# A change to a kernel

A Trainium2 kernel in raw Bass. Each change is traced through the code before it is run; then its result is given, and at the end why.

## The inputs

From the reference program:

~~~python
kernel_name = 'mk_seq_postln_d1_jaxref_r4_e3fa3f'
~~~

The reference program's inputs, by name, type and shape:

~~~text
L0_attn_x: float32 [4, 1024, 256]
L0_attn_w_wave: float32 [256, 24]
L0_attn_b_wave: float32 [24]
L0_attn_w_query: float32 [256, 128]
L0_attn_b_query: float32 [128]
L0_attn_key_weight: float32 [16]
L0_attn_w_se1: float32 [256, 64]
L0_attn_b_se1: float32 [64]
L0_attn_w_se2: float32 [64, 256]
L0_attn_b_se2: float32 [256]
L0_attn_w_out: float32 [256, 256]
L0_ffn_ln1_w: float32 [256]
L0_ffn_ln1_b: float32 [256]
L0_ffn_w_qkv: float32 [256, 768]
L0_ffn_w_proj: float32 [256, 256]
L0_ffn_ln2_w: float32 [256]
L0_ffn_ln2_b: float32 [256]
L0_ffn_gate_w: float32 [256, 8]
L0_ffn_gate_b: float32 [8]
L0_ffn_w1: float32 [8, 256, 1024]
L0_ffn_w2: float32 [8, 1024, 256]
~~~

## The kernel

This version passes the check below. Parts that the changes do not touch are left out, as marked.

~~~python
import concourse.bass as bass
from concourse import mybir
from contextlib import ExitStack
F32 = mybir.dt.float32
BF16 = mybir.dt.bfloat16
I32 = mybir.dt.int32
U16 = mybir.dt.uint16
ALU = mybir.AluOpType
ACT = mybir.ActivationFunctionType
AX = mybir.AxisListType
P = 128
B, L, C = 4, 1024, 256
TOKENS = B * L
TILES = TOKENS // P
BT = L // P
KC = C // P
# ... lines 17 to 19 left out
NW = 3 * WH + WH * POS
SE = C // 4
H, DK = 16, 16
E, HID = 8, 1024
MT = TILES + E - 1
REGION = TOKENS + P
ROW = 2 * C + 4
EPS = 1e-5
class Chain:
    def __init__(self, eng, sem, base=0):
        self.eng, self.sem, self.base, self.n = eng, sem, base, 0
# ... lines 31 to 34 left out
    def wait(self, n=None):
# ... lines 36 to 39 left out
def build(nc, io, dr):
    with ExitStack() as top:
        sems = {}
        def sem(name):
            assert name not in sems
            sems[name] = top.enter_context(nc.semaphore(name))
            return sems[name]
        def sb(ctx, name, shape, dt=F32):
            return ctx.enter_context(nc.sbuf_tensor(name, shape, dt))
        def ps(ctx, name, shape, dt=F32):
            return ctx.enter_context(nc.psum_tensor(name, shape, dt))
        ident = sb(top, "ident", [P, P])
# ... lines 52 to 69 left out
        w2 = sb(top, "w2", [P, HID // P, E, C])
        w_in = sem("experts_in")
        with ExitStack() as ctx:
            attention(nc, sem, lambda *a: sb(ctx, *a), lambda *a: ps(ctx, *a), io, dr, ident, w1, w2, w_in, proj_loads, projs_in)
        expert, at = sb(top, "expert", [1, MT], I32), sb(top, "tile_row", [1, MT], I32)
# ... lines 75 to 100 left out
def project_waves(nc, sem, sb, ps, io, ident, kw, tanhs, qk):
# ... lines 102 to 104 left out
    bias = sb("pw_bias", [P, NW])
# ... lines 106 to 108 left out
    pT = ps("pw_pT", [P, KC, L])
    pW = ps("pw_pW", [P, BT // 2, 2, C])
    w_in, x_in = sem("wave_w_in"), [sem(f"wave_x_in{i}") for i in range(2)]
    turned, evac, mm = sem("wave_x_turned"), sem("wave_xT_ready"), sem("wave_projected")
# ... lines 113 to 116 left out
    def row(a, n):
        return a.rearrange("(o n) -> o n", o=1).to_broadcast([P, n])
    with nc.Block() as block:
# ... lines 120 to 126 left out
        def _(a):
# ... lines 128 to 130 left out
            a.dma_start(bias[:, 3 * WH:NW], row(io["L0_attn_b_query"], WH * POS)).then_inc(w_in, 16)
            a.dma_start(kw[:], row(io["L0_attn_key_weight"], POS)).then_inc(w_in, 16)
            def evacuate(b):
                a.wait_ge(turned, b + 1)
                if b >= 2:
                    a.wait_ge(mm, b - 1)
                nc.scalar.copy(xT[b % 2][:, 1, :], pT[:, 1, :]).then_inc(evac, 1)
            evacuate(0)
            for b in range(B):
# ... lines 140 to 147 left out
                at = tanhs[:, b * BT:(b + 1) * BT, :, :]
                nc.scalar.activation(at[:, :, 0:3:2, :], act4[:, :, 0:3:2, :], ACT.Tanh, scale=0.5).then_inc(tanhed, 1)
                nc.scalar.activation(at[:, :, 1, :], act4[:, :, 1, :], ACT.Tanh).then_inc(tanhed, 1)
            a.wait_ge(tanhed, 2 * B)
        @block.tensor
        def _(pe):
            def turn(b):
                pe.wait_ge(x_in[b % 2], 16 * (b // 2 + 1))
                if b:
                    pe.wait_ge(evac, 2 * b)
                for k in range(KC):
                    for t in range(BT):
                        last = nc.tensor.transpose(pT[:, k, t * P:(t + 1) * P], xb[b % 2][:, t, k * P:(k + 1) * P], ident[:])
                last.then_inc(turned, 1)
            turn(0)
            pe.wait_ge(w_in, 5 * 16)
# ... lines 164 to 176 left out
        def _(dve):
            def evacuate(b):
                dve.wait_ge(turned, b + 1)
                if b >= 2:
                    dve.wait_ge(mm, b - 1)
                nc.vector.tensor_copy(xT[b % 2][:, 0, :], pT[:, 0, :]).then_inc(evac, 1)
            evacuate(0)
            dve.wait_ge(w_in, 5 * 16)
            for b in range(B):
# ... lines 186 to 190 left out
                nc.vector.tensor_tensor(pre[:].rearrange("p (s t) n -> p s t n", t=2), pW3,
                                        bias[:].unsqueeze(1).unsqueeze(1).to_broadcast([P, BT // 2, 2, NW]),
                                        ALU.add).then_inc(biased, 1)
                dve.wait_ge(silued, b + 1)
                nc.vector.tensor_tensor(prod[:].rearrange("p t (h d) -> p (t h) d", h=WH),
                                        act[:, :, 3 * WH:NW].rearrange("p t (h d) -> p t h d", h=WH),
                                        kw[:].unsqueeze(1).to_broadcast([P, BT * WH, POS]).rearrange("p (t h) d -> p t h d", h=WH),
                                        ALU.mult).then_inc(qprod, 1)
# ... lines 199 to 202 left out
def wave_normalisers(nc, sem, sb, par, tanhs, qk, dr):
# ... lines 204 to 220 left out
    consts, d, acted, asked = sem("wn_consts"), sem("wn_dve"), sem("wn_acted"), sem("wn_asked")
# ... lines 222 to 229 left out
    with nc.Block() as block:
        @block.gpsimd
        def _(pool):
            nc.gpsimd.iota(lpos[:], pattern=[[0, B], [P, BT]], base=0, channel_multiplier=1,
                           allow_small_or_imprecise_dtypes=True).then_inc(consts, 1)
            nc.gpsimd.iota(steps[:], pattern=[[1, STEPS]], base=-REACH, channel_multiplier=0,
                           allow_small_or_imprecise_dtypes=True).then_inc(consts, 1)
            nc.gpsimd.iota(ks[:], pattern=[[1, NK]], base=0, channel_multiplier=0,
                           allow_small_or_imprecise_dtypes=True).then_inc(consts, 1)
            nc.gpsimd.iota(far[:], pattern=[[-1, NK]], base=1000, channel_multiplier=0,
                           allow_small_or_imprecise_dtypes=True).then_inc(consts, 1)
        @block.vector
        def _(dve):
# ... lines 243 to 251 left out
            dve.wait_ge(consts, 4)
# ... lines 253 to 284 left out
            v.scalar_tensor_tensor(out=lnD[:], in0=Z[:], scalar=1e-8, in1=Es[:], op0=ALU.mult, op1=ALU.add).then_inc(asked, 1)
# ... lines 286 to 288 left out
        def _(a):
            a.wait_ge(asked, 1)
            nc.scalar.activation(big[:], big2[:], ACT.Exp).then_inc(acted, 1)
            nc.scalar.activation(env[:], tk[:], ACT.Exp, scale=-1.0).then_inc(acted, 1)
            a.wait_ge(asked, 2)
            nc.scalar.activation(m2[:], lnD[:], ACT.Ln).then_inc(acted, 1)
def wave_sampling(nc, sem, sb, ps, io, dr, ident, identb, par, later, later_in):
    MAGIC = 1.5 * 2.0 ** 23
    NEAR, EDGE = 2, 16
# ... lines 298 to 316 left out
    RING = 3
# ... lines 318 to 326 left out
    with ExitStack() as ctx:
# ... lines 328 to 355 left out
        with nc.Block() as block, nc.allow_non_contiguous_dma(reason="per-channel vectors"):
            @block.sync
            def _(sp):
# ... lines 359 to 365 left out
                def store(n, hq):
                    sp.wait_ge(acc_out, OUT0 + n * 2 + hq + 1)
                    sp.dma_start(outT[hq, :, bass.ds(n * (G * P), G * P)], ot[hq][:]).then_inc(ot_out[hq], 16)
# ... lines 369 to 387 left out
            def _(pool):
# ... lines 389 to 396 left out
                def unit(n, g):
                    pool.wait_ge(full, FULL0 + (n - 1) * UCH + NCH)
                    for r in range(G):
                        pool.wait_ge(kstep, KSTEP0 + (n * G + r + 1) * KSTEPS)
                        nc.gpsimd.tensor_tensor(HE[:, r, :, :, :], edges(HB[g][:], [0, QUAD], g, r), none, ALU.add).then_inc(hit_edge, 1)
                    for q in range(2):
                        pool.wait_ge(full, FULL0 + (n - 1) * UCH + NCH * (1 + QUAD * (q + 1)))
                        for r in range(G):
                            pool.wait_ge(ready, READY0 + (n * WH + QUAD * q + QUAD - 1) * G + r + 1)
                            nc.gpsimd.tensor_tensor(AE[q][:, r, :, :, :], edges(A[:], [WTOT, QUAD], g, r), none, ALU.add).then_inc(edge, 1)
# ... lines 407 to 412 left out
            def _(a):
                a.sem_inc(ready, READY0)
                a.sem_inc(acc_out, OUT0)
                def locate(n, g, r):
                    t = bass.ds(n * G + r, 1)
                    a.wait_ge(rounded, n * G + r + 1)
                    nc.scalar.activation(raw[r % 2][:, 0:width[g][r]], mrows(g, r), ACT.Identity,
                                         bias=par["mid"][:, t], scale=par["invf"][:, t]).then_inc(raw_ready, 1)
                def place(n, g, r):
                    w, t = width[g][r], bass.ds(n * G + r, 1)
                    a.wait_ge(rounded, ROUNDED0 + n * G + r + 1)
                    nc.scalar.activation(pos[r % 2][:, 0:w], step[r % 2][:, 0:w], ACT.Identity,
                                         bias=par["lpos"][:, t], scale=par["freq"][:, t]).then_inc(placed, 1)
                def exps(n, g, h):
# ... lines 427 to 429 left out
                    for r in range(G):
# ... lines 431 to 433 left out
                        nc.scalar.activation(A[:, h % QUAD, cols(g, r)], KB[g][:, cols(g, r)], ACT.Exp,
                                             bias=par["beta"][:, t, h], scale=par["alpha"][:, t, h]).then_inc(ready, 1)
# ... lines 436 to 467 left out
            def _(dve):
# ... lines 469 to 473 left out
                def steps(n, g, r, link):
                    w, k = width[g][r], n * G + r
                    t, u = bass.ds(n * G + r, 1), r % 2
                    if link == 0:
                        dve.wait_ge(raw_ready, k + 1)
                        v.tensor_scalar(step[u][:, 0:w], raw[u][:, 0:w], MAGIC, MAGIC, ALU.add, ALU.subtract).then_inc(whole, 1)
# ... lines 480 to 486 left out
                    elif link == LATER:
                        dve.wait_ge(placed, k + 1)
                        v.scalar_tensor_tensor(out=pos[u][:, 0:w], in0=pos[u][:, 0:w], scalar=par["phase"][:, t],
                                               in1=mrows(g, r), op0=ALU.add, op1=ALU.subtract).then_inc(kstep, 1)
# ... lines 491 to 501 left out
                def drain(n, g, c, h):
# ... lines 503 to 509 left out
                    else:
                        v.tensor_tensor(AT[h // QUAD][:, home(h, m[0]):home(h, m[-1]) + 1, :].rearrange("p s l -> p (s l)"),
                                        p[:, 0:len(m) * P], mask, ALU.mult).then_inc(free, 1)
# ... lines 513 to 535 left out
            def _(pe):
                pe.sem_inc(full, FULL0)
                pe.sem_inc(mm, MM0)
                def turn(n, g, h, c):
                    if c == 0 and h is None:
                        pe.wait_ge(kstep, KSTEP0 + (n + 1) * G * KSTEPS)
                    elif c == 0:
                        pe.wait_ge(ready, READY0 + (n * WH + h + 1) * G)
                    q = (c if h is None else NCH * (1 + h) + c)
                    pe.wait_ge(free, n * UCH + q + 1)
                    p, m = pA[q % RING], chunk(h, c)
                    if m[-1] >= NS:
                        if h is None:
                            pe.wait_ge(hit_edge, n * G + G)
                        else:
                            pe.wait_ge(edge, 2 * G * n + G * (h // QUAD + 1))
                    for s in m:
                        to = slice((s - m[0]) * P, (s - m[0] + 1) * P)
                        if s < NS:
                            j, r = slots[g][s]
                            at = off[g][r] + EDGE + (j - near(g, r)[0]) * P
                            hit, a = HB[g][:, at:at + P], A[:, (h or 0) % QUAD, at:at + P]
                        else:
                            hit = HE[:, s - NS, :, :, :].rearrange("p h e n -> p (h e n)")
                            a = AE[(h or 0) // QUAD][:, s - NS, :, :, :].rearrange("p h e n -> p (h e n)")
                        if h is None:
                            last = nc.tensor.transpose(p[:].bitcast(BF16)[:, to], hit, identb[:])
                        else:
                            last = nc.tensor.transpose(p[:, to], a, ident[:])
                    last.then_inc(full, 1)
                def products(n, g, hq, i):
# ... lines 567 to 577 left out
                    rs = [r for jj, r in slots[g] if jj == j]
# ... lines 579 to 606 left out
def gate_weights(sb, io):
    wse1, wse2, wout = sb("gp_wse1", [P, KC, SE]), sb("gp_wse2", [SE, KC, P]), sb("gp_wout", [P, KC, C])
    wqkv, bse1, bse2 = sb("gp_wqkv", [P, KC, 3 * C]), sb("gp_bse1", [SE, 1]), sb("gp_bse2", [P, KC])
    ln_w, ln_b = sb("gp_lnw", [P, KC]), sb("gp_lnb", [P, KC])
# ... lines 611 to 619 left out
def gate_and_project(nc, sem, sb, ps, io, dr, ident, weights, w_in):
    T = 4
    N = T * P
    CHUNKS = TOKENS // N
    PARTS = 6
    wse1, wse2, wout, wqkv, bse1, bse2, ln_w, ln_b = weights
# ... lines 626 to 628 left out
    so, res, y0, n1 = sb("gp_so", [P, T, C]), sb("gp_res", [P, T, C]), sb("gp_y0", [P, T, C]), sb("gp_n1", [P, T, C])
    st, mv = sb("gp_st", [P, T, 6]), sb("gp_mv", [P, T, 2])
    eps, power = sb("gp_eps", [P, T]), sb("gp_power", [P, T])
    seen = sb("gp_seen", [P, 1])
    ve, rs, vn, rs2 = (sb("gp_" + n, [P, T]) for n in ("ve", "rs", "vn", "rs2"))
    zT = sb("gp_zT", [P, KC, N])
# ... lines 635 to 639 left out
    o_in, x_in, ones, half = (sem("gp_" + n) for n in ("o_in", "x_in", "consts", "half_bias"))
    se1, silu1, se2, tanhed, gate, outed, silu3 = (sem("gp_" + n) for n in ("se1", "silu1", "se2", "tanh", "gated", "wout", "silu3"))
    added, stats, aggred, inv, y0d, n1d, turned, zd = (sem("gp_" + n) for n in ("added", "stats", "aggr", "rstd", "y0", "n1", "turned", "z"))
    part, hi, left, midd, lo, vd = (sem("gp_" + n) for n in ("part", "hi", "rest", "mid", "lo", "v"))
    y_out, v_out, waited = sem("gp_y_out"), sem("gp_v_out"), sem("gp_waited")
# ... lines 645 to 657 left out
    with nc.Block() as block, nc.allow_non_contiguous_dma(reason="per-channel vectors"):
        @block.sync
        def _(sp):
            def load_sums(i):
                if not isinstance(i, int) or i >= 2:
                    sp.wait_ge(se1, i)
                sp.dma_start(oT[:, bass.ds(i % 2, 1), :, :].rearrange("p o k n -> p (o k) n"), oT_d[:, :, bass.ds(i * N, N)]).then_inc(o_in, 16)
            def load_x(i):
                sp.wait_ge(added, i)
# ... lines 667 to 672 left out
            def store_v(c):
                sp.wait_ge(vd, c * 2 + 2)
                sp.dma_start(tokens(dr["v"], c), vb[:].rearrange("p t h d -> p t (h d)")).then_inc(v_out, 16)
            def chunk(i, prev):
# ... lines 677 to 684 left out
                sp.dma_start(tokens(dr["y0"], i), y0[:]).then_inc(y_out, 16)
# ... lines 686 to 706 left out
        def _(a):
            a.wait_ge(half, 1)
            def gate_in(i):
# ... lines 710 to 712 left out
                nc.scalar.activation(s1[:], p1[:], ACT.Silu, bias=bse1[:, 0:1]).then_inc(silu1, 1)
            def gate_out(i):
                if not isinstance(i, int) or i:
                    a.wait_ge(gate, i)
                for k in range(KC):
                    a.wait_ge(se2, i * KC + k + 1)
                    nc.scalar.activation(th[:, k, :], pA[:, k, :], ACT.Tanh, bias=hb2[:, k:k + 1], scale=0.5).then_inc(tanhed, 1)
            def output(i):
                a.wait_ge(outed, i + 1)
                a.wait_ge(added, i)
                nc.scalar.activation(so[:], pO[:], ACT.Silu, scale=0.5).then_inc(silu3, 1)
            def z(i):
                a.wait_ge(turned, i + 1)
                for k in range(KC):
                    nc.scalar.activation(zT[:, k, :], pA[:, k, :], ACT.Identity, bias=ln_b[:, k:k + 1],
                                         scale=ln_w[:, k:k + 1]).then_inc(zd, 1)
            def top(c, q):
# ... lines 730 to 732 left out
                a.activation(split[u][:, 0, :], pQ[q % 3][:], ACT.Copy, scale=DK ** -0.5 if q < 2 else 1.0).then_inc(hi, 1)
# ... lines 734 to 764 left out
        def _(dve):
            v = nc.vector
            dve.wait_ge(w_in, WAITS)
            v.tensor_scalar(hb2[:], bse2[:], 0.5, None, ALU.mult).then_inc(half, 1)
            def remain(c, q):
# ... lines 770 to 772 left out
                v.scalar_tensor_tensor(out=rest[u][:], in0=pQ[q % 3][:], scalar=DK ** -0.5 if q < 2 else 1.0,
                                       in1=split[u][:, 0, :], op0=ALU.mult, op1=ALU.subtract).then_inc(left, 1)
            def gate_sums(i):
# ... lines 776 to 778 left out
                v.scalar_tensor_tensor(out=gated[:], in0=th[:], scalar=1.0,
                                       in1=oT[:, bass.ds(i % 2, 1), :, :].rearrange("p o k n -> p (o k) n"), op0=ALU.add,
                                       op1=ALU.mult).then_inc(gate, 1)
            def chunk(i, prev, more):
                dve.wait_ge(silu3, i + 1)
                dve.wait_ge(x_in, i * 16 + 16)
                v.tensor_tensor(res[:], so[:], xc[:], ALU.add).then_inc(added, 1)
                dve.wait_ge(added, i + 1)
                for t in range(T):
                    v.bn_stats(st[:, t, :], res[:, t, :]).then_inc(stats, 1)
                dve.wait_ge(stats, i * T + T)
                v.tensor_copy(seen[:], st[:, T - 1, 0:1]).then_inc(waited, 1)
                for t in range(T):
                    v.bn_aggr(mv[:, t, :], st[:, t, :]).then_inc(aggred, 1)
# ... lines 793 to 795 left out
                dve.wait_ge(inv, i * INV + 2)
                if not isinstance(i, int) or i:
                    dve.wait_ge(y_out, i * 16)
                for t in range(T):
                    v.tensor_scalar(y0[:, t, :], res[:, t, :], mv[:, t, 0:1], rs[:, t:t + 1],
                                    ALU.subtract, ALU.mult).then_inc(y0d, 1)
                dve.wait_ge(inv, i * INV + INV)
                for t in range(T):
                    dve.wait_ge(y0d, i * T + t + 1)
                    v.tensor_scalar(n1[:, t, :], y0[:, t, :], rs2[:, t:t + 1], None, ALU.mult).then_inc(n1d, 1)
# ... lines 806 to 816 left out
        def _(pool):
# ... lines 818 to 822 left out
            def low(c, q):
                u = q % 2
                pool.wait_ge(midd, c * 4 + q + 1)
                g.tensor_tensor(split[u][:, 2, :], rest[u][:], split[u][:, 1, :], ALU.subtract).then_inc(lo, 1)
            def chunk(i, prev):
                c = Chain(pool, inv, i * INV)
                pool.wait_ge(aggred, i * T + T)
# ... lines 830 to 846 left out
        def _(pe):
            pe.wait_ge(w_in, WAITS)
            def parts(c, q):
                pe.wait_ge(zd, c * KC + KC)
# ... lines 851 to 873 left out
            def excite(i):
                pe.wait_ge(silu1, i + 1)
                if not isinstance(i, int) or i >= 2:
                    pe.wait_ge(zd, (i - 1) * KC)
                for k in range(KC):
                    nc.tensor.matmul(pA[:, k, :], wse2[:, k, :], s1[:], start=True, stop=True).then_inc(se2, 1)
            def chunk(i, prev, more):
# ... lines 881 to 900 left out
                pe.wait_ge(tanhed, (i + 2) * KC if more else (i + 1) * KC)
# ... lines 902 to 905 left out
                last.then_inc(turned, 1)
# ... lines 907 to 911 left out
def attention(nc, sem, sb, ps, io, dr, ident, w1, w2, w_in, later, later_in):
# ... lines 913 to 919 left out
    RING = 4
# ... lines 921 to 946 left out
    with nc.Block() as block, nc.allow_non_contiguous_dma(reason="per-channel vectors"):
# ... lines 948 to 971 left out
        def _(sp):
# ... lines 973 to 975 left out
            def load(i, u):
                b, pair = place(i, u)
                def part(d, n):
                    return d[n, bass.ds(pair * (2 * DK), 2 * DK), bass.ds(b * L, L)].rearrange("(h d) n -> d h n", d=DK)
                for n, (pq, pk) in enumerate(STACK):
                    rows = slice(n * DK, (n + 1) * DK)
                    sp.dma_start(qst[u][rows, :, :], part(dr["qs"], pq)).then_inc(ld[u], 16)
                    sp.dma_start(kst[u][rows, :, :], part(dr["ks"], pk)).then_inc(ld[u], 16)
                sp.dma_start(vst[u][:].rearrange("p t h d -> p t (h d)"),
                             dr["v"][bass.ds(b * L, L), bass.ds(pair * (4 * DK), 4 * DK)].rearrange("(t p) n -> p t n", p=P)).then_inc(v_in[u], 16)
# ... lines 986 to 997 left out
            def unit(w, i, u):
# ... lines 999 to 1002 left out
                if u % 2:
                    q, hc = u // 2, HID // P // 2
                    sp.dma_start(w1[:, q, bass.ds(i, 1), :], io["L0_ffn_w1"][bass.ds(i, 1), q * P:(q + 1) * P, :].rearrange("e p n -> p e n")).then_inc(w_in, 16)
                    sp.dma_start(w2[:, q * hc:(q + 1) * hc, bass.ds(i, 1), :],
                                 io["L0_ffn_w2"][bass.ds(i, 1), q * hc * P:(q + 1) * hc * P, :].rearrange("e (t p) n -> p t e n", p=P)).then_inc(w_in, 16)
# ... lines 1008 to 1022 left out
            sp.wait_ge(w_in, 16 * 2 * 2 * E)
# ... lines 1024 to 1045 left out
        def _(dve):
# ... lines 1047 to 1071 left out
            def normalise(w, i, u):
                dve.wait_ge(rd, w + 1)
                if u % 2 == 0:
                    dve.wait_ge(y_out[u // 2], i * 32)
                v.tensor_tensor(yn[u // 2][:, :, u % 2, :].rearrange("p t (h d) -> p t h d", h=2), pm[:, :, :, 0:DK],
                                rden[:].unsqueeze(3).to_broadcast([P, 8, 2, DK]), ALU.mult).then_inc(yd, 1)
# ... lines 1078 to 1105 left out
        def _(pe):
# ... lines 1107 to 1114 left out
            def turn_tops(w):
                pe.wait_ge(topped, w + 1)
                nc.tensor.transpose(negT, top_[:], ident[:]).then_inc(topT, 1)
# ... lines 1118 to 1129 left out
            def values(w, u, s):
# ... lines 1131 to 1133 left out
                for p in range(2):
                    for h in range(2):
                        at = (2 * p + h) * 2 * DK
# ... lines 1137 to 1177 left out
def projection_weights(sb, io):
    wp, gw, gb = sb("pg_wproj", [P, KC, C]), sb("pg_gw", [P, KC, E]), sb("pg_gb", [P, E])
    ln_w, ln_b = sb("pg_lnw", [P, KC]), sb("pg_lnb", [P, KC])
# ... lines 1181 to 1186 left out
def project_and_route(nc, sem, sb, ps, io, dr, ident, weights, w_in, expert, at):
    T = 4
    N = T * P
    CHUNKS = TOKENS // N
    INV = 2
    wp, gw, gb, ln_w, ln_b = weights
    yc, y0 = sb("pg_y", [P, T, C]), sb("pg_y0", [P, 2 * T, C])
    yT, zT = sb("pg_yT", [P, KC, N]), sb("pg_zT", [P, KC, N])
    RING = 3
# ... lines 1196 to 1203 left out
    tiles, start, base = sb("pg_tiles", [1, E]), sb("pg_start", [1, E]), sb("pg_base", [1, E])
    cum = [sb(f"pg_cum{i}", [1, E]) for i in range(2)]
    js, past, begun, owner, spot = sb("pg_js", [1, MT]), *(sb("pg_" + n, [1, MT, E]) for n in ("past", "begun", "owner", "spot"))
    exf, atf, extra, js128 = (sb("pg_" + n, [1, MT]) for n in ("exf", "atf", "extra", "js128"))
    x2, nc2 = sb("pg_x2", [P, T, C]), sb("pg_n2", [P, T, C])
    st, mv, seen = sb("pg_st", [P, T, 6]), sb("pg_mv", [P, T, 2]), sb("pg_seen", [P, 1])
    eps, power, ve, rs = (sb("pg_" + n, [P, T]) for n in ("eps", "power", "ve", "rs"))
    pY, pO, pN, pG = ps("pg_pY", [P, KC, N]), ps("pg_pO", [P, T, C]), ps("pg_pN", [P, KC, N]), ps("pg_pG", [P, T, E])
    pC = ps("pg_pC", [P, T + 1, E])
    kept, summed, numbered, hotd, counted, placed, padded, route, table = (sem("pg_" + n) for n in (
        "kept", "summed", "numbered", "hot", "counted", "placed", "padded", "route", "table"))
    sent = [sem(f"pg_sent{i}") for i in range(RING)]
    pads_sent = sem("pg_pads_sent")
    MAGIC = 1.5 * 2.0 ** 23
    y_in, consts = (sem("pg_" + n) for n in ("y_in", "consts"))
    y0_in = [sem(f"pg_y0_in{i}") for i in range(2)]
    turned, yTd, outed, added, stats, waited, aggred, inv, n2d, nT, zd, gated = (sem("pg_" + n) for n in (
        "turned", "yT", "projected", "added", "stats", "waited", "aggr", "rstd", "n2", "n2T", "zT", "gate"))
    ROUTE, PLACES, CONSTS = 5, 4, 13
    WAITS = 16 * len(weights)
    def tokens(d, i):
        return d[bass.ds(i * N, N), :].rearrange("(t p) c -> p t c", p=P)
    def skewed(eng, chunk):
        chunk(0, None, None)
        chunk(1, 0, None)
        with eng.Fori(2, CHUNKS - 1) as i:
            chunk(i, i - 1, i - 2)
        chunk(CHUNKS - 1, CHUNKS - 2, CHUNKS - 3)
        chunk(None, CHUNKS - 1, CHUNKS - 2)
        chunk(None, None, CHUNKS - 1)
    with nc.Block() as block, nc.allow_non_contiguous_dma(reason="per-channel vectors"):
        @block.sync
        def _(sp):
            def each(i, u):
                if not isinstance(i, int) or i:
                    sp.wait_ge(turned, i)
                sp.dma_start(yc[:], tokens(dr["Y"], i)).then_inc(y_in, 16)
                if not isinstance(i, int) or i >= 2:
                    sp.wait_ge(summed, i - 1)
                sp.dma_start(y0[:, u * T:(u + 1) * T, :], tokens(dr["y0"], i)).then_inc(y0_in[u], 16)
            each(0, 0)
            each(1, 1)
            with sp.Fori(1, CHUNKS // 2) as k:
# ... lines 1247 to 1249 left out
        def _(pool):
            g = nc.gpsimd
            def count(dst, pattern, base=0, channel=0):
                g.iota(dst, pattern=pattern, base=base, channel_multiplier=channel,
                       allow_small_or_imprecise_dtypes=True).then_inc(consts, 1)
            g.memset(eps[:], EPS).then_inc(consts, 1)
            g.memset(power[:], -0.5).then_inc(consts, 1)
            g.memset(ones[:], 1.0).then_inc(consts, 1)
            g.memset(padrow[:], 0.0).then_inc(consts, 1)
            pool.wait_ge(consts, 4)
            g.affine_select(out=lower[:], in_=ones[:], compare_op=ALU.is_gt, fill=0.0, base=0,
                            pattern=[[1, P]], channel_multiplier=-1).then_inc(consts, 1)
            count(back[:], [[-1, E]], base=E)
            count(next_[:], [[REGION, E]])
            count(region[:], [[REGION, E]])
            count(lane[:], [[1, 1]], channel=1)
            count(js[:], [[1, MT]])
            count(js128[:], [[P, MT]])
            count(padrow[:, 2 * C:2 * C + 1].bitcast(I32), [[1, 1]], base=TOKENS, channel=1)
            g.memset(rows[:, :, 2 * C:], 0.0).then_inc(consts, 1)
            pool.wait_ge(consts, CONSTS)
            def send(i):
# ... lines 1272 to 1274 left out
                for t in range(T):
                    pool.indirect_dma_start(out=dr["routed"], out_offset=bass.IndirectOffsetOnAxis(ap=slot[:, i * T + t:i * T + t + 1], axis=0),
                                            in_=rows[:, i % RING * T + t, :], in_offset=None).then_inc(sent[i % RING], 16)
            for i in range(CHUNKS):
                pool.wait_ge(aggred, i * T + T)
                if i:
                    pool.wait_ge(n2d, i * T)
                g.tensor_tensor(ve[:], mv[:, :, 1], eps[:], ALU.add).then_inc(inv, 1)
                pool.wait_ge(inv, i * INV + 1)
                g.tensor_tensor(rs[:], ve[:], power[:], ALU.pow).then_inc(inv, 1)
                mine_ = slice(i % RING * T, (i % RING + 1) * T)
                if i >= RING:
                    pool.wait_ge(sent[i % RING], i // RING * T * 16)
                g.tensor_tensor(rows[:, mine_, C:2 * C], x2[:], y0[:, i % 2 * T:(i % 2 + 1) * T, :], ALU.add).then_inc(summed, 1)
                for t in range(T):
                    g.iota(rows[:, i % RING * T + t, 2 * C:2 * C + 1].bitcast(I32), pattern=[[1, 1]],
# ... lines 1291 to 1296 left out
            for e in range(E):
                pool.indirect_dma_start(out=dr["routed"], out_offset=bass.IndirectOffsetOnAxis(ap=pad[:, e:e + 1], axis=0),
                                        in_=padrow[:], in_offset=None).then_inc(pads_sent, 16)
            for u in range(RING):
                pool.wait_ge(sent[u], len(range(u, CHUNKS, RING)) * T * 16)
            pool.wait_ge(pads_sent, E * 16)
        @block.scalar
        def _(a):
            def turn_out(i):
                a.wait_ge(turned, i + 1)
                if not isinstance(i, int) or i:
                    a.wait_ge(outed, i)
                a.copy(yT[:], pY[:]).then_inc(yTd, 1)
            turn_out(0)
            def chunk(i, prev, pp):
                if i is not None and not (isinstance(i, int) and i == CHUNKS - 1):
                    turn_out(i + 1)
                if prev is not None:
                    a.wait_ge(nT, prev + 1)
                    a.wait_ge(gated, prev)
                    a.wait_ge(w_in, WAITS)
                    for k in range(KC):
                        a.activation(zT[:, k, :], pN[:, k, :], ACT.Identity, bias=ln_b[:, k:k + 1],
                                     scale=ln_w[:, k:k + 1]).then_inc(zd, 1)
                if prev is not None:
                    a.wait_ge(summed, prev + 1)
                    a.wait_ge(n2d, prev * T + T)
                    a.copy(rows[:, bass.ds(prev % RING * T, T), 0:C], nc2[:]).then_inc(kept, 1)
            a.wait_ge(w_in, WAITS)
            skewed(a, chunk)
        @block.vector
        def _(dve):
            v = nc.vector
            dve.wait_ge(w_in, WAITS)
            dve.wait_ge(consts, CONSTS)
            def each_token(a):
                return a[:].unsqueeze(2).to_broadcast([P, T, E])
            def each_expert(a):
                return a[:].unsqueeze(1).to_broadcast([P, T, E])
            def route_chunk(i):
                c = Chain(dve, route, i * (ROUTE + PLACES))
                dve.wait_ge(gated, i + 1)
                c.link(v.tensor_tensor(logits[:], pG[:], each_expert(gb), ALU.add))
                c.link(v.tensor_reduce(top1[:], logits[:], AX.X, ALU.max))
                c.link(v.tensor_tensor(eq[:], logits[:], each_token(top1), ALU.is_equal))
                c.link(v.tensor_tensor(m8[:], eq[:], each_expert(back), ALU.mult))
# ... lines 1343 to 1345 left out
            def place_chunk(i, before):
                c = Chain(dve, route, i * (ROUTE + PLACES) + before)
                dve.wait_ge(counted, i + 1)
                c.link(v.tensor_tensor(place[:], pC[:, 0:T, :], each_expert(next_), ALU.add))
                c.link(v.tensor_tensor(next_[:], next_[:], pC[:, T, :], ALU.add))
                c.link(v.tensor_tensor(mine[:], place[:], hot[:], ALU.mult))
                c.link(v.reduce_sum(slotf[:], mine[:], AX.X))
                v.tensor_copy(slot[:, bass.ds(i * T, T)], slotf[:]).then_inc(placed, 1)
                assert c.n == PLACES
            def chunk(i, prev, pp):
                if i is not None:
                    dve.wait_ge(outed, i + 1)
                    dve.wait_ge(y0_in[0], (i // 2 + 1) * 16)
                    if not isinstance(i, int) or i:
                        dve.wait_ge(y0_in[1], (i + 1) // 2 * 16)
                    dve.wait_ge(summed, i)
                    if not isinstance(i, int) or i:
                        dve.wait_ge(n2d, i * T)
                    v.tensor_tensor(x2[:], pO[:], y0[:, bass.ds(i % 2 * T, T), :], ALU.add).then_inc(added, 1)
                    dve.wait_ge(added, i + 1)
                    for t in range(T):
                        v.bn_stats(st[:, t, :], x2[:, t, :]).then_inc(stats, 1)
                    dve.wait_ge(stats, i * T + T)
                    v.tensor_copy(seen[:], st[:, T - 1, 0:1]).then_inc(waited, 1)
                    for t in range(T):
                        v.bn_aggr(mv[:, t, :], st[:, t, :]).then_inc(aggred, 1)
                if i is not None:
                    dve.wait_ge(inv, i * INV + INV)
                    dve.wait_ge(nT, i)
                    dve.wait_ge(kept, i)
                    for t in range(T):
                        v.tensor_scalar(nc2[:, t, :], x2[:, t, :], mv[:, t, 0:1], rs[:, t:t + 1],
                                        ALU.subtract, ALU.mult).then_inc(n2d, 1)
# ... lines 1379 to 1382 left out
            skewed(dve, chunk)
            c = Chain(dve, table)
            dve.wait_ge(placed, CHUNKS)
            v.tensor_scalar(padf[:], next_[:], lane[:], None, ALU.add).then_inc(padded, 1)
            dve.wait_ge(padded, 1)
            v.tensor_copy(pad[:], padf[:]).then_inc(padded, 1)
            c.link(v.tensor_tensor(tiles[:], next_[0:1, :], region[0:1, :], ALU.subtract))
            c.link(v.tensor_scalar(tiles[:], tiles[:], 1.0 / P, 127.0 / P - 0.5 + 1.0 / 256, ALU.mult, ALU.add))
            c.link(v.tensor_scalar(tiles[:], tiles[:], MAGIC, MAGIC, ALU.add, ALU.subtract))
            c.link(v.tensor_copy(cum[0][:], tiles[:]))
            w, n = 0, 1
            while n < E:
                c.did(v.tensor_copy(cum[1 - w][:, 0:n], cum[w][:, 0:n]))
                c.link(v.tensor_tensor(cum[1 - w][:, n:], cum[w][:, n:], cum[w][:, :E - n], ALU.add))
                w, n = 1 - w, 2 * n
            def each_tile(a):
                return a[:].unsqueeze(1).to_broadcast([1, MT, E])
            def for_experts(a):
                return a[:].unsqueeze(2).to_broadcast([1, MT, E])
            c.link(v.tensor_tensor(start[:], cum[w][:], tiles[:], ALU.subtract))
            c.did(v.tensor_tensor(past[:], for_experts(js), each_tile(cum[w]), ALU.is_ge))
            c.link(v.tensor_tensor(begun[:], for_experts(js), each_tile(start), ALU.is_ge))
            c.link(v.tensor_scalar(start[:], start[:], -float(P), None, ALU.mult))
            c.link(v.tensor_tensor(base[:], start[:], region[0:1, :], ALU.add))
            c.did(v.tensor_tensor(owner[:], begun[:], past[:], ALU.subtract))
            c.link(v.tensor_tensor(spot[:], for_experts(js128), each_tile(base), ALU.add))
            c.link(v.tensor_tensor(spot[:], spot[:], owner[:], ALU.mult))
            c.did(v.reduce_sum(atf[:], spot[:], AX.X))
            c.did(v.reduce_sum(exf[:], past[:], AX.X))
            c.link(v.tensor_scalar(extra[:], past[:, :, E - 1], next_[0:1, E - 1:E], None, ALU.mult))
            c.link(v.tensor_tensor(atf[:], atf[:], extra[:], ALU.add))
            c.link(v.tensor_scalar(exf[:], exf[:], float(E - 1), None, ALU.min))
            c.did(v.tensor_copy(at[:], atf[:]))
            c.link(v.tensor_copy(expert[:], exf[:]))
        @block.tensor
        def _(pe):
            pe.wait_ge(w_in, WAITS)
            pe.wait_ge(consts, CONSTS)
            def turn(i):
                pe.wait_ge(y_in, i * 16 + 16)
                if not isinstance(i, int) or i:
                    pe.wait_ge(yTd, i)
                for t in range(T):
                    for k in range(KC):
                        last = nc.tensor.transpose(pY[:, k, t * P:(t + 1) * P], yc[:, t, k * P:(k + 1) * P], ident[:])
                last.then_inc(turned, 1)
            turn(0)
            def chunk(i, prev, pp):
                if i is not None:
                    pe.wait_ge(yTd, i + 1)
                    pe.wait_ge(added, i)
                    for t in range(T):
                        for k in range(KC):
                            last = nc.tensor.matmul(pO[:, t, :], yT[:, k, t * P:(t + 1) * P], wp[:, k, :],
                                                    start=(k == 0), stop=(k == KC - 1))
                    last.then_inc(outed, 1)
                if i is not None and not (isinstance(i, int) and i == CHUNKS - 1):
                    turn(i + 1)
                if prev is not None:
                    pe.wait_ge(zd, prev * KC)
                    pe.wait_ge(n2d, prev * T + T)
                    for t in range(T):
                        for k in range(KC):
                            last = nc.tensor.transpose(pN[:, k, t * P:(t + 1) * P], nc2[:, t, k * P:(k + 1) * P], ident[:])
                    last.then_inc(nT, 1)
                if pp is not None:
                    pe.wait_ge(hotd, pp + 1)
                    for t in range(T):
                        for b in range(t):
                            nc.tensor.matmul(pC[:, t, :], ones[:], hot[:, b, :], start=(b == 0), stop=False)
                        nc.tensor.matmul(pC[:, t, :], lower[:], hot[:, t, :], start=(t == 0), stop=True)
                    for t in range(T):
                        last = nc.tensor.matmul(pC[:, T, :], ones[:], hot[:, t, :], start=(t == 0), stop=(t == T - 1))
                    last.then_inc(counted, 1)
                if prev is not None:
                    pe.wait_ge(zd, prev * KC + KC)
                    if pp is not None:
                        pe.wait_ge(hotd, prev)
                    for t in range(T):
                        for k in range(KC):
                            last = nc.tensor.matmul(pG[:, t, :], zT[:, k, t * P:(t + 1) * P], gw[:, k, :],
                                                    start=(k == 0), stop=(k == KC - 1))
                    last.then_inc(gated, 1)
# ... lines 1466 to 1505 stand in the diff
            g = nc.gpsimd
            g.memset(eps[:], EPS).then_inc(consts, 1)
# ... lines 1508 to 1515 stand in the diff
                g.tensor_tensor(ve[:], mv[:, 1:2], eps[:], ALU.add).then_inc(inv, 1)
                pool.wait_ge(inv, 2 * j + 1)
                g.tensor_tensor(rs[:], ve[:], power[:], ALU.pow).then_inc(inv, 1)
                pool.wait_ge(outd, j + 1)
                pool.indirect_dma_start(out=out, out_offset=bass.IndirectOffsetOnAxis(ap=res[:, j % RES, C:C + 1].bitcast(I32), axis=0),
                                        in_=xo[:, j % OUTS, :], in_offset=None, bounds_check=TOKENS - 1,
                                        oob_is_err=False).then_inc(sent[j % 2], 16)
            for u in range(2):
                pool.wait_ge(sent[u], len(range(u, MT, 2)) * 16)
        @block.scalar
        def _(a):
# ... lines 1527 to 1607 stand in the diff
    "qs": ([3, C, TOKENS], BF16),
    "ks": ([3, C, TOKENS], BF16),
    "v": ([TOKENS, H * 2 * DK], F32),
    "Y": ([TOKENS, C], F32),
    "routed": ([E * REGION, ROW], F32),
}
_INS = ["L0_attn_x", "L0_attn_w_wave", "L0_attn_b_wave", "L0_attn_w_query", "L0_attn_b_query", "L0_attn_key_weight",
        "L0_attn_w_se1", "L0_attn_b_se1", "L0_attn_w_se2", "L0_attn_b_se2", "L0_attn_w_out",
        "L0_ffn_ln1_w", "L0_ffn_ln1_b", "L0_ffn_w_qkv", "L0_ffn_w_proj", "L0_ffn_ln2_w", "L0_ffn_ln2_b",
        "L0_ffn_gate_w", "L0_ffn_gate_b", "L0_ffn_w1", "L0_ffn_w2"]
def kernel(**inputs):
    import numpy as _np
    import concourse.bacc as _bacc
    from concourse.bass_utils import run_bass_kernel_spmd as _run
    nc = _bacc.Bacc("TRN2", target_bir_lowering=False, num_devices=1)
    arrays, io = {}, {}
    for name in _INS:
        a = _np.ascontiguousarray(inputs[name])
        arrays[f"in_{name}"] = a
        io[name] = nc.dram_tensor(f"in_{name}", list(a.shape), mybir.dt.from_np(a.dtype), kind="ExternalInput").ap()
    io["out"] = nc.dram_tensor("out_0", [B, L, C], F32, kind="ExternalOutput").ap()
    dr = {n: nc.dram_tensor(f"scratch_{n}", shape, dt, kind="Internal").ap() for n, (shape, dt) in SCRATCH.items()}
    build(nc, io, dr)
    r = _run(nc, [arrays], core_ids=[0])
    return r.results[0]["out_0"]
~~~

## The check

Each version is built for the chip and then run in the instruction-level simulator with its race detector on. The run must end, and the outputs must be finite and agree with the reference within bounds. A version can fail by a data race, a semaphore race, a deadlock, NaN or inf, wrong values, a read of memory that it has not written, or a refusal by the build. The simulator fills memory that was never written with NaN and refuses most reads of bytes that still belong to an earlier tile.

## Change 1, to the kernel above

~~~diff
--- before.py
+++ after.py
@@ -1466,40 +1466,38 @@
             skewed(pe, chunk)
 def experts(nc, sem, sb, ps, io, dr, ident, w1, w2, expert, at):
     HC = HID // P
+    Q = 32
     ln_w, ln_b = sb("ex_lnw", [P, KC]), sb("ex_lnb", [P, KC])
     RES, OUTS = 8, 4
-    z = sb("ex_z", [P, C])
+    z = [sb(f"ex_z{i}", [P, C]) for i in range(2)]
     res = sb("ex_res", [P, RES, ROW - C])
     x, xo, st, mv, seen = sb("ex_x", [P, C]), sb("ex_out", [P, OUTS, C]), sb("ex_st", [P, 6]), sb("ex_mv", [P, 2]), sb("ex_seen", [P, 1])
     eps, power, ve, rs = (sb("ex_" + n, [P, 1]) for n in ("eps", "power", "ve", "rs"))
-    zT = sb("ex_zT", [P, KC, P])
-    hs, hT = sb("ex_h", [P, HID]), sb("ex_hT", [P, HC, P])
-    pZ, pH, pT, pY = ps("ex_pZ", [P, KC, P]), ps("ex_pH", [P, HID]), ps("ex_pT", [P, HC, P]), ps("ex_pY", [P, C])
-    w_in, z_in, turned, zd, up, gelu, hturned, hTd, down, added = (sem("ex_" + n) for n in (
-        "w_in", "z_in", "turned", "zT", "up", "gelu", "h_turned", "hT", "down", "added"))
+    zT = [sb(f"ex_zT{i}", [P, KC, P]) for i in range(2)]
+    hs, hT = ([sb(f"ex_{n}{i}", [P, HC, P]) for i in range(2)] for n in ("h", "hT"))
+    pZ = [ps(f"ex_pZ{i}", [P, KC, 2 * P]) for i in range(2)]
+    pH, pY = ps("ex_pH", [P, HID]), [ps(f"ex_pY{i}", [P, 2 * C]) for i in range(2)]
+    w_in, turned, zd, up, gelu, hTd, down, added = (sem("ex_" + n) for n in (
+        "w_in", "turned", "zT", "up", "gelu", "hT", "down", "added"))
+    z_in = [sem(f"ex_z_in{i}") for i in range(2)]
     res_in, consts, stats, waited, aggred, inv, outd = (sem("ex_" + n) for n in ("res_in", "consts", "stats", "waited", "aggr", "rstd", "out"))
     sent = [sem(f"ex_sent{i}") for i in range(2)]
     out = io["out"].rearrange("b l c -> (b l) c")
-    def skewed(eng, tile):
-        tile(0, None, True)
-        tile(1, 0, True)
-        with eng.Fori(2, MT - 1) as j:
-            tile(j, j - 1, True)
-        tile(MT - 1, MT - 2, False)
-        tile(None, MT - 1, False)
     with nc.Block() as block, nc.allow_non_contiguous_dma(reason="per-channel vectors"):
         @block.sync
         def _(sp):
+            def load(j):
+                row = sp.value_load(at[0:1, j:j + 1], min_val=0, max_val=E * REGION - P)
+                if j >= 2:
+                    sp.wait_ge(turned, j - 1)
+                sp.dma_start(z[j % 2][:], dr["routed"][bass.ds(row, P), 0:C]).then_inc(z_in[j % 2], 16)
+                if j >= RES:
+                    sp.wait_ge(sent[j % 2], (j - RES) // 2 * 16 + 16)
+                sp.dma_start(res[:, j % RES, :], dr["routed"][bass.ds(row, P), C:ROW]).then_inc(res_in, 16)
+            load(0)
             sp.dma_start(ln_w[:], io["L0_ffn_ln2_w"].rearrange("(k p) -> p k", p=P)).then_inc(w_in, 16)
             sp.dma_start(ln_b[:], io["L0_ffn_ln2_b"].rearrange("(k p) -> p k", p=P)).then_inc(w_in, 16)
-            def load(j):
-                row = sp.value_load(at[0:1, bass.ds(j, 1)], min_val=0, max_val=E * REGION - P)
-                if not isinstance(j, int) or j:
-                    sp.wait_ge(turned, j)
-                sp.dma_start(z[:], dr["routed"][bass.ds(row, P), 0:C]).then_inc(z_in, 16)
-                sp.dma_start(res[:, bass.ds(j % RES, 1), :].rearrange("p o c -> p (o c)"), dr["routed"][bass.ds(row, P), C:ROW]).then_inc(res_in, 16)
-            load(0)
-            with sp.Fori(1, MT) as j:
+            for j in range(1, MT):
                 load(j)
         @block.gpsimd
         def _(pool):
@@ -1508,8 +1506,6 @@
             g.memset(power[:], -0.5).then_inc(consts, 1)
             pool.wait_ge(consts, 2)
             for j in range(MT):
-                if j >= 2:
-                    pool.wait_ge(sent[j % 2], j // 2 * 16)
                 pool.wait_ge(aggred, j + 1)
                 if j:
                     pool.wait_ge(outd, j)
@@ -1527,81 +1523,93 @@
             a.wait_ge(w_in, 32)
             def norm(j):
                 a.wait_ge(turned, j + 1)
-                a.wait_ge(up, j)
+                if j >= 2:
+                    a.wait_ge(up, j - 1)
                 for k in range(KC):
-                    a.activation(zT[:, k, :], pZ[:, k, :], ACT.Identity, bias=ln_b[:, k:k + 1], scale=ln_w[:, k:k + 1]).then_inc(zd, 1)
-            def tile(j, prev, more):
-                if j is not None:
-                    a.wait_ge(up, j + 1)
-                    a.wait_ge(hturned, j)
-                    a.activation(hs[:], pH[:], ACT.Gelu_apprx_tanh).then_inc(gelu, 1)
-                if more:
+                    a.activation(zT[j % 2][:, k, :], pZ[j % 2][:, k, 0:P], ACT.Identity, bias=ln_b[:, k:k + 1],
+                                 scale=ln_w[:, k:k + 1]).then_inc(zd, 1)
+            norm(0)
+            for j in range(MT):
+                a.wait_ge(up, j + 1)
+                if j >= 2:
+                    a.wait_ge(hTd, j - 1)
+                a.activation(hs[j % 2][:].rearrange("p c n -> p (c n)"), pH[:], ACT.Gelu_apprx_tanh).then_inc(gelu, 1)
+                if j + 1 < MT:
                     norm(j + 1)
-            norm(0)
-            skewed(a, tile)
         @block.vector
         def _(dve):
             v = nc.vector
-            def tile(j, prev, more):
-                if prev is not None:
-                    dve.wait_ge(down, prev + 1)
-                    dve.wait_ge(res_in, prev * 16 + 16)
-                    if not isinstance(prev, int) or prev:
-                        dve.wait_ge(outd, prev)
-                    v.tensor_tensor(x[:], pY[:], res[:, bass.ds(prev % RES, 1), 0:C].rearrange("p o c -> p (o c)"), ALU.add).then_inc(added, 1)
-                    dve.wait_ge(added, prev + 1)
-                    v.bn_stats(st[:], x[:]).then_inc(stats, 1)
-                    dve.wait_ge(stats, prev + 1)
-                    v.tensor_copy(seen[:], st[:, 0:1]).then_inc(waited, 1)
-                    v.bn_aggr(mv[:], st[:]).then_inc(aggred, 1)
-                if j is not None:
-                    dve.wait_ge(hturned, j + 1)
-                    if prev is not None:
-                        dve.wait_ge(down, j)
-                    v.tensor_copy(hT[:], pT[:]).then_inc(hTd, 1)
-                if prev is not None:
-                    dve.wait_ge(inv, prev * 2 + 2)
-                    v.tensor_scalar(xo[:, bass.ds(prev % OUTS, 1), :].rearrange("p o c -> p (o c)"), x[:], mv[:, 0:1], rs[:],
-                                    ALU.subtract, ALU.mult).then_inc(outd, 1)
-            skewed(dve, tile)
+            def turn_h(j, lanes):
+                u = j % 2
+                if 0 in lanes:
+                    dve.wait_ge(gelu, j + 1)
+                    if j >= 2:
+                        dve.wait_ge(down, j - 1)
+                for q in lanes:
+                    for b in range(P // Q):
+                        last = v.transpose(hT[u][b * Q:(b + 1) * Q, :, q * Q:(q + 1) * Q], hs[u][q * Q:(q + 1) * Q, :, b * Q:(b + 1) * Q])
+                if P // Q - 1 in lanes:
+                    last.then_inc(hTd, 1)
+            def add(j):
+                dve.wait_ge(down, j + 1)
+                dve.wait_ge(res_in, j * 16 + 16)
+                if j:
+                    dve.wait_ge(outd, j)
+                v.tensor_tensor(x[:], pY[j % 2][:, 0:C], res[:, j % RES, 0:C], ALU.add).then_inc(added, 1)
+                dve.wait_ge(added, j + 1)
+                v.bn_stats(st[:], x[:]).then_inc(stats, 1)
+                dve.wait_ge(stats, j + 1)
+                v.tensor_copy(seen[:], st[:, 0:1]).then_inc(waited, 1)
+                if j:
+                    dve.wait_ge(inv, j * 2)
+                v.bn_aggr(mv[:], st[:]).then_inc(aggred, 1)
+            def normalise(j):
+                dve.wait_ge(inv, j * 2 + 2)
+                if j >= OUTS:
+                    dve.wait_ge(sent[j % 2], (j - OUTS) // 2 * 16 + 16)
+                v.tensor_scalar(xo[:, j % OUTS, :], x[:], mv[:, 0:1], rs[:], ALU.subtract, ALU.mult).then_inc(outd, 1)
+            for j in range(MT + 2):
+                if j < MT:
+                    turn_h(j, range(0, 2))
+                if j >= 2:
+                    add(j - 2)
+                if j < MT:
+                    turn_h(j, range(2, 4))
+                if j >= 2:
+                    normalise(j - 2)
         @block.tensor
         def _(pe):
             def turn(j):
-                pe.wait_ge(z_in, j * 16 + 16)
-                pe.wait_ge(zd, j * KC)
+                pe.wait_ge(z_in[j % 2], j // 2 * 16 + 16)
+                if j >= 2:
+                    pe.wait_ge(zd, (j - 1) * KC)
                 for k in range(KC):
-                    last = nc.tensor.transpose(pZ[:, k, :], z[:, k * P:(k + 1) * P], ident[:])
+                    last = nc.tensor.transpose(pZ[j % 2][:, k, 0:P], z[j % 2][:, k * P:(k + 1) * P], ident[:])
                 last.then_inc(turned, 1)
             def which(j):
-                return pe.value_load(expert[0:1, bass.ds(j, 1)], min_val=0, max_val=E - 1)
-            def tile(j, prev, more):
-                if j is not None:
+                return pe.value_load(expert[0:1, j:j + 1], min_val=0, max_val=E - 1)
+            turn(0)
+            for j in range(MT + 2):
+                if j < MT:
                     e = which(j)
                     pe.wait_ge(zd, j * KC + KC)
-                    pe.wait_ge(gelu, j)
+                    if j:
+                        pe.wait_ge(gelu, j)
                     for n in range(HID // 512):
                         for k in range(KC):
-                            last = nc.tensor.matmul(pH[:, n * 512:(n + 1) * 512], zT[:, k, :],
+                            last = nc.tensor.matmul(pH[:, n * 512:(n + 1) * 512], zT[j % 2][:, k, :],
                                                     w1[:, k, bass.ds(e, 1), n * 512:(n + 1) * 512], start=(k == 0), stop=(k == KC - 1))
                     last.then_inc(up, 1)
-                if more:
+                if j + 1 < MT:
                     turn(j + 1)
-                if prev is not None:
-                    e = which(prev)
-                    pe.wait_ge(hTd, prev + 1)
-                    if j is None or not isinstance(j, int) or prev:
-                        pe.wait_ge(added, prev)
+                if j >= 2:
+                    e = which(j - 2)
+                    pe.wait_ge(hTd, j - 1)
+                    if j >= 4:
+                        pe.wait_ge(added, j - 3)
                     for c in range(HC):
-                        last = nc.tensor.matmul(pY[:], hT[:, c, :], w2[:, c, bass.ds(e, 1), :], start=(c == 0), stop=(c == HC - 1))
+                        last = nc.tensor.matmul(pY[j % 2][:, 0:C], hT[j % 2][:, c, :], w2[:, c, bass.ds(e, 1), :], start=(c == 0), stop=(c == HC - 1))
                     last.then_inc(down, 1)
-                if j is not None:
-                    pe.wait_ge(gelu, j + 1)
-                    pe.wait_ge(hTd, j)
-                    for c in range(HC):
-                        last = nc.tensor.transpose(pT[:, c, :], hs[:, c * P:(c + 1) * P], ident[:])
-                    last.then_inc(hturned, 1)
-            turn(0)
-            skewed(pe, tile)
 SCRATCH = {
     "outT": ([C, TOKENS], F32),
     "y0": ([TOKENS, C], F32),
~~~

### Trace

1. The diff in order, all in `experts`. MT = 32 + 8 - 1 = 39.
   - Allocations: `z`, `zT`, `hs`, `hT`, `pZ`, `pY` become pairs; `pT` and `hturned` go; `z_in` becomes a pair; `Q = 32`. `skewed` goes.
   - SP: unrolled `load(j)` with new waits on `turned` and `sent`; load 0 comes before the ln loads.
   - Pool: the wait on `sent[j % 2]` before each tile is removed.
   - ScalarE: `norm` waits `up >= j - 1`; Gelu waits `hTd >= j - 1`.
   - VectorE: 32×32 transposes replace the PE transposes and the PSUM copy; `add` and `normalise` run two tiles late, with waits on `inv` and `sent`.
   - PE: `up(j)`, `turn(j+1)`, `down(j-2)`.

2. Space. PSUM: each `pZ` is 2·256·4 = 2 KiB, one bank. `pH` is 4 KiB, two banks. Each `pY` is 512·4 = 2 KiB, one bank. That makes six banks of eight, and each half of a pair owns a whole bank. SBUF: the new `hs` and `hT` take 16 KiB instead of 8, and `z` and `zT` add 2 KiB. If `w1` is fp32 like `w2`, the two hold 128 KiB, and the expert buffers come to about 34 KiB. That is far below 208 KiB.

3. Ring `z`. `load(j)` waits `turned >= j - 1`, so tiles 0..j-2 are turned. At j=2 the value is 1, meaning tile 0 has left `z[0]`. PE waits `z_in[j % 2] >= j // 2 * 16 + 16`: j=0 gives 16, j=2 gives 32, j=38 gives 320, and even tiles 0..38 are 20 loads, 320. Load j+2 starts only after `turned` for tile j, itself after the wait on load j. Each `z_in` therefore has one DMA in flight.

4. `pZ` and `zT`. `turn(j)` waits `zd >= (j - 1) * KC`: at j=2 that is 2, both activations of tile 0, the last readers of `pZ[0]`. `norm(j)` waits `up >= j - 1`: at j=2 that is 1, so `up(0)` has read `zT[0]`. PE writing `pZ[1]` while ScalarE reads `pZ[0]` involves different banks, so no bank conflict arises. Both transposes of a tile write 128 columns each at offsets 0 and 256; nothing accumulates there.

5. `pH`. Up(j) waits `gelu >= j` for j > 0, so Gelu(j-1) has finished reading. Gelu(j) waits `up >= j + 1`. Each 512-column half is one bank with its own `start` at k=0.

6. `hs` and `hT`. Gelu(2) waits `hTd >= 1`, so tile 0's transposes have read `hs[0]`. `turn_h(j)` waits `gelu >= j + 1` and, at j=2, `down >= 1`, so `hT[0]` has been consumed by down(0). These waits stand only under `0 in lanes`, but the second call for the same j is later on the same engine, and both counts only grow. Closed.

7. Is one increment for sixteen transposes enough? `last.then_inc(hTd, 1)` runs in the second call, on lane 3, block 3. The Trainium skill's PSUM page states that VectorE's queue is strict FIFO. The VectorE page's DRAIN section has the next op start after the pipe empties, unless it is not held. That leaves a thin overlap at starts, yet the last instruction still finishes behind the earlier ones on that pipeline. Every transpose of the tile precedes it. All sources are ScalarE output already awaited, so no transpose reads another's result.

8. Values of the transposes. Source `hs[u][q*32.., :, b*32..]` is [32, 8, 32]; the destination has the same shape at partitions b*32 and columns q*32. Each 32×32 block yields `hT[b*32+j, c, q*32+i] = hs[q*32+i, c, b*32+j]`. Over q and b all of 128×8×128 is written. The matmul needs hidden index on partitions and tokens along columns, which `hT[:, c, :]` gives. Both operands are SBUF fp32; VectorE does 32-blocks into SBUF. The page names no dtype bar for four-byte elements. There is only one SBUF input, so the quadrant hang rule does not apply.

9. `pY`. At PE trip j, down(j-2) waits `hTd >= j - 1`, meaning tile j-2. For j=4 it waits `added >= 1`, so add(0) has released `pY[0]`. At j=40 it waits 37, covering tile 36, same slot as tile 38. `add(j)` waits `down >= j + 1`. VectorE may read one pair member while PE writes the other bank.

10. Statistics. `add(j)` waits `outd >= j` before writing `x`, and `inv >= 2j` before overwriting `mv`; pool's read of `mv` for j-1 bears count 2j-1. Pool writes `rs` for j only after `outd >= j`. `normalise(j)` waits `inv >= 2j + 2`. `st` is read after `stats >= j + 1`.

11. Pool's removed wait protected `xo` and, through order, `res`. New cover: `normalise(j)` waits `sent[j % 2] >= (j - 4) // 2 * 16 + 16`. At j=4 that is 16 (send 0), at j=5 `sent[1]` 16 (send 1), at j=38 288, being even sends 0..34. Slot j%4 is thus free. `load(j)` for `res` at j=8 waits 16, send 0; at j=38 waits 256, even sends 0..30. Add(j-8) is earlier still than its send.

12. Can different sends meet those `sent` waits? Send 2 may be issued before send 0 ends, since normalise(2) has no wait. Then `sent[0] >= 16` at normalise(4) has two outstanding DMAs on one semaphore. The DMA page warns that such a count can fill from the later DMA on silicon, so the old wait gave stricter protection. For the checker, the printed passing code holds a like case: `res_in` had load j+1's DMA issued after only `turned >= j + 1`, while VectorE waited `res_in >= 16(j+1)`. Both DMAs were in flight there on one queue, and that version passed. Here both sends come from the gpsimd queue, indirect. The analogy is good but not proof; this stays the main doubt.

13. Concurrent indirect writes to `out`: before, sends j and j-1 already overlapped in flight. Tokens are distinct; pad rows exceed the bound.

14. `res_in` after: several loads on one queue and one semaphore, still the old kind.

15. Deadlock. VectorE trip j needs gelu(j) and down(j-2). Down(j-2) is at PE trip j behind up(j) and turn(j+1), needing hTd(j-2) from VectorE trip j-2. Gelu(j) needs hTd(j-2) as well. Turn(j+1) needs the `z` load of load(j+1), which may stand behind send(j-8); normalise(j-8) is at VectorE trip j-6. Normalise(j-2) needs send(j-6), already issuable. Last trips j=39, 40 do down(37), down(38), add and normalise of 37, 38; pool reaches `outd >= 39`. No cycle.

16. Registers: 39 and 78 unrolled `value_load` calls have short lives, and Bacc allocates registers. No printed limit is broken.

17. Weighing: every ring closes with real counts, shapes and banks fit, and no cycle exists. The riskiest new access is the reuse of `xo[:, j % OUTS, :]`, closed by `dve.wait_ge(sent[j % 2], (j - OUTS) // 2 * 16 + 16)`, with the two-in-flight count as the remaining chance of a semaphore race. A pass is forecast.

Verdict before the run: it passes the check (chance of passing: 63 in 100).

### Result

The version failed with a semaphore race.

~~~text
SemaphoreRace: Pool (I-12761) increments semaphore 238:ex_sent0 from 16 to 32 and is not ordered after SP (I-19198)'s wait for it >= 16, which can be met by Pool (I-12743) (incremented it to 16) and also by this update: on hardware the wait may pass after either.
~~~

## Trying a fix

Step 12 found it: send 2 lifts `ex_sent0` from 16 to 32 unordered after send 0, so SP's wait for 16 in `load(8)` is ambiguous, as is `normalise(4)`'s. Restoring Pool's removed wait just before the send orders each pair for every waiter.

~~~diff
--- before.py
+++ after.py
@@ -1514,4 +1514,6 @@
                 g.tensor_tensor(rs[:], ve[:], power[:], ALU.pow).then_inc(inv, 1)
                 pool.wait_ge(outd, j + 1)
+                if j >= 2:
+                    pool.wait_ge(sent[j % 2], j // 2 * 16)
                 pool.indirect_dma_start(out=out, out_offset=bass.IndirectOffsetOnAxis(ap=res[:, j % RES, C:C + 1].bitcast(I32), axis=0),
                                         in_=xo[:, j % OUTS, :], in_offset=None, bounds_check=TOKENS - 1,
~~~

Send 2 now follows `sent[0] >= 16`, and send 38 follows 304, the nineteen earlier even sends. Every later increment is thus ordered after those that SP's and VectorE's waits count. Pool waits only for sends already issued, so no cycle arises, and no space is added. What remains is a hidden fault: the single `hTd` increment, the 3-D transposes, or `res_in`, whose several loads share one SP queue as before. A pass is likelier than not. Chance of passing: 77 in 100.

The patched version passed the check.

The pass confirms that ordering each send after the earlier one on its semaphore removes the race; the patched version was not run on a chip. The patch cures the fault by putting back a wait that the change took out, now just before the send. It gives up the overlap of sends j and j-2. One `sent` semaphore per `xo` slot is another place to mend, not tried.

## Why change 1 failed

An increment that a wait does not count is safe if it is ordered after the wait or after the increments counted. Before the change, Pool's own wait gave that order, and neither SP nor VectorE waited on `sent`.

By the Trainium skill's page on DMA, each engine posts its +1 independently, so on a chip parts of sends 0 and 2 could together make the 16, and `normalise(4)` could overwrite `xo` slot 0 while an engine still reads it for send 0 (not run). SP's wait in `load(8)` could pass early in the same way.

The trace in hindsight. Step 12 went wrong after finding the exact pattern: it left it as a doubt because `res_in` had passed with overlapping loads. That assumed that the loads on `res_in` and the sends stood alike, without looking for other cover that the loads might have, and it set the page's warning about silicon aside for a simulator pass.

Step 11 treated the removed line only as protection for `xo` and `res`. It missed that the line also ordered the increments of one semaphore, so its conclusion "Slot j%4 is thus free" does not follow from the count. Listing the waits left before send 2 would have shown that none covers send 0.

Step 14 closes `res_in` as "still the old kind" without an argument, and the patched version passes with it unchanged. Its loads had other cover to look for: until the last tiles, `down(j)` stands behind `turn(j + 3)`, which waits for a `z` load issued after the `res` load of tile j. Issue order alone would not be enough, but both loads have 128 partitions outermost and so use all 16 engines, and each engine's semaphore write lands after its earlier writes. Whether the check passes `res_in` for this reason is not shown. The sends had no such later wait. Step 17's "every ring closes with real counts" does not hold for `xo` and `res`, and it named the `xo` wait as closing the reuse although that wait was itself ambiguous.

To carry over. For each wait for at least a count, above all where a change removes or adds a wait on that semaphore, check that each increment the wait does not count is ordered after the wait or after the increments it counts, or that the waiter already has other cover for the increments it counts, such as an earlier wait for a later load on the same queue; a correct target count alone does not prove which DMA supplied it.
